# A change to a kernel

A Trainium2 kernel in raw Bass. Each change is traced through the code before it is run; then its result is given, and at the end why.

## The inputs

From the reference program:

~~~python
kernel_name = 'mk_adaln_attn_ffn_d1_seqx_r8_9083c5'
~~~

The reference program's inputs, by name, type and shape:

~~~text
x: float32 [64, 32, 128]
cond_1024: float32 [64, 128]
mask_Bx1x1xS_ff0: float32 [64, 1, 1, 32]
L0_cond_c_attn_w: float32 [128, 384]
L0_cond_c_attn_b: float32 [384]
L0_cond_c_proj_w: float32 [128, 128]
L0_cond_c_proj_b: float32 [128]
L0_cond_uk_w: float32 [128, 128]
L0_cond_uk_b: float32 [128]
L0_cond_uv_w: float32 [128, 128]
L0_cond_uv_b: float32 [128]
L0_attn_q_proj_w: float32 [128, 128]
L0_attn_k_proj_w: float32 [128, 128]
L0_attn_v_proj_w: float32 [128, 128]
L0_attn_b_proj_w: float32 [4, 128]
L0_attn_q_conv_w: float32 [128, 4]
L0_attn_k_conv_w: float32 [128, 4]
L0_attn_v_conv_w: float32 [128, 4]
L0_attn_fir_short_w: float32 [4, 32, 7]
L0_attn_fir_long_w: float32 [4, 32, 31]
L0_attn_alpha: float32 [4, 1]
L0_attn_gmix_w1: float32 [256, 128]
L0_attn_gmix_b1: float32 [256]
L0_attn_gmix_w2: float32 [16, 256]
L0_attn_gmix_b2: float32 [16]
L0_attn_o_norm_w: float32 [32]
L0_attn_o_proj_w: float32 [128, 128]
L0_cond2_WQ_w: float32 [128, 1024]
L0_cond2_WQ_b: float32 [1024]
L0_cond2_WK_w: float32 [128, 1024]
L0_cond2_WK_b: float32 [1024]
L0_cond2_WV_w: float32 [128, 1024]
L0_cond2_WV_b: float32 [1024]
L0_cond2_WO_w: float32 [1024, 128]
L0_cond2_WO_b: float32 [128]
L0_ffn_router_w: float32 [8, 128]
L0_ffn_router_b: float32 [8]
L0_ffn_fc1_w: float32 [8, 512, 128]
L0_ffn_fc1_b: float32 [8, 512]
L0_ffn_fc2_w: float32 [8, 128, 512]
L0_ffn_fc2_b: float32 [8, 128]
L0_ffn_layer_scale: float32 [8, 128]
~~~

## The kernel

This version passes the check below. Parts that the changes do not touch are left out, as marked.

~~~python
import numpy as np
import concourse.bass as bass
from concourse import mybir
from contextlib import ExitStack
NB, L, D = 64, 32, 128
N = NB * L
P = 128
T = N // P
J = P // L
CH = 4
NC = N // CH
H1, D1 = 16, 8
G1 = 4
K1 = L + 1
H2, D2 = 4, 32
DS = 24
H3, D3 = 16, 64
C3 = H3 * D3 // P
K3 = L + 2
E, HID = 8, 512
HC = HID // P
CAP = int(1.2 * (N // E + 1))
SLOTS = E * CAP
TH, NH = T // 2, N // 2
AREA_A = 15200
AREA = AREA_A + 19744
XROWS = SLOTS + 2 * N
SCOLS = -(-SLOTS // P)
YROWS = 3 * N + SLOTS
PADW = L + 3
NEG = -1e30
# ... lines 32 to 38 stand in the diff
           ("bpT", H2), ("gw1T", 2 * D), ("gw2T", 2 * H1), ("opT", D), ("wq3", C3 * P), ("wk3", C3 * P),
           ("wv3", C3 * P), ("wo3", C3 * P), ("rwT", E),
           ("cwq", 4), ("cwk", 4), ("cwv", 4),
           ("firs", 7), ("firl", 31), ("gb1", 2), ("onw", 1), ("bq3", C3), ("bk3", C3), ("bv3", C3), ("bo3", 1),
           ("fb1", E * HC), ("fb2", E), ("lsc", E),
           ("gb2r", H1), ("alphar", 4), ("rbr", E)]
def offsets(fields):
    at, out = 0, {}
    for name, width in fields:
        out[name] = (at, width)
        at += width
    return out, at
def program(nc, xT, w, cst, mask, fc1, fc2, xscr, yscr, nscr, vscr, uscr, zscr, out):
    fp32, i32 = mybir.dt.float32, mybir.dt.int32
    ALU, ACT, AX = mybir.AluOpType, mybir.ActivationFunctionType, mybir.AxisListType
    wo, WW = offsets(WEIGHTS)
    co, CW = offsets(CONSTS)
    ctx = ExitStack()
    with ctx:
        def sb(name, cols, parts=P, dt=fp32):
            return ctx.enter_context(nc.sbuf_tensor(name, [parts, cols], dt))
        def sem(name):
            return ctx.enter_context(nc.semaphore(name))
        W = sb("W", WW)
        Cn = sb("Cn", CW)
        XT = sb("XT", N)
        hT = sb("hT", N)
        Z2 = sb("Z2", T * P, 64)
        kimg = sb("kimg", NB)
        vimg = sb("vimg", NB)
        ak3 = sb("ak3", C3 * NB)
        av3 = sb("av3", C3 * NB)
        SM = sb("SM", 2464)
        AR = sb("AR", AREA)
        PS = ctx.enter_context(nc.psum_tensor("PS", [P, 8, 512], fp32))
        def wt(name, a=0, b=None):
            o, n = wo[name]
            return W[:, o + a:o + (n if b is None else b)]
        def cs(name, a=0, b=None):
            o, n = co[name]
            return Cn[:, o + a:o + (n if b is None else b)]
        def ar(at, n, parts=P):
            return AR[0:parts, at:at + n]
        small_at = [0]
        def small(n):
            a = small_at[0]
            small_at[0] += n
            return SM[:, a:a + n]
        ident = cs("ident")
        def br(at, n):
            return AR[:, AREA_A + at:AREA_A + at + n]
        def bank(i, cols=512, at=0):
            return PS[:, i, at:at + cols]
        Qd = ar(0, 4096).rearrange("p (g n) -> p g n", g=G1)
        K0 = ar(4096, 1056).rearrange("p (g t k) -> p g t k", g=G1, t=TH)
# ... lines 94 to 115 left out
        g1T = br(0, 2 * NH).rearrange("p (m n) -> p m n", m=2)
        fl = br(2240, NH).rearrange("p (b l) -> p b l", b=NB // 2)
        O = br(3360, NH).rearrange("p (t h c) -> p t h c", t=TH, h=H2)
        OS = br(4384, NH).rearrange("p (t h c) -> p t h c", t=TH, h=H2)
        OT = br(5408, NH)
        VB = br(6432, NH).rearrange("p (h t c) -> p h t c", h=H2, t=TH)
        PN = br(6432, NH).rearrange("p (i k) -> p i k", i=L)
        U = br(7456, NH).rearrange("p (i c) -> p i c", i=L)
        prod = [br(8480 + NH * i, NH).rearrange("p (b l) -> p b l", b=NB // 2) for i in range(2)]
        DV = br(8480, 3 * NH).rearrange("p (t r c) -> p t r c", t=TH, r=3)
        DD = br(2240, NH).rearrange("p (t h c) -> p t h c", t=TH, h=H2)
        fs = br(10528, NH).rearrange("p (b l) -> p b l", b=NB // 2)
        GN = br(11552, 2048).rearrange("p (h t n) -> p h t n", h=H2, t=TH)
        tmpU = br(11552, 31 * L).rearrange("p (i c) -> p i c", i=31)
        tmpP = br(8480, 31 * (D2 - DS)).rearrange("p (i c) -> p i c", i=31)
        UT = br(12576, NH).rearrange("p (h t c) -> p h t c", h=H2, t=TH)
        GA = br(13600, 2048).rearrange("p (h t n) -> p h t n", h=H2, t=TH)
        BR = br(15648, 4096).rearrange("p (t r h c) -> p t r h c", t=TH, r=4, h=H2)
        beta, nk, nq, cf1, cf2 = (small(TH * H2).rearrange("p (h t) -> p h t", h=H2) for _ in range(5))
        gate, mu, sd, bmx = (small(TH * 16).rearrange("p (t r h) -> p t r h", t=TH, r=4) for _ in range(4))
        lmx, oms = (small(TH * 4).rearrange("p (t h) -> p t h", t=TH) for _ in range(2))
        qs = ar(0, 1024).rearrange("p (c n) -> p c n", c=C3)
        kpl = ar(1024, 1024).rearrange("p (c n) -> p c n", c=C3)
        kx3 = ar(2048, 2176).rearrange("p (c j h k) -> p c j h k", c=C3, j=J, h=2)
        kt3 = ar(4224, 1024)
        Sc = ar(5248, 544).rearrange("p (h k) -> p h k", h=H3)
        P3 = ar(5792, 544).rearrange("p (h k) -> p h k", h=H3)
        Pn3 = ar(6336, 512)
        PTc = ar(6848, 512)
        PTd = ar(7360, 1024).rearrange("p (h i q) -> p h i q", h=H3, i=2)
        aT3 = ar(8384, 1024).rearrange("p (c n) -> p c n", c=C3)
        Pie3 = ar(9408, 64).rearrange("p (j h) -> p j h", j=J)
        PiT3 = AR[0:64, 9472:9600]
        YT = ar(9600, 128)
        EZ = ar(12304, SCOLS * (D + 1)).rearrange("p (a c) -> p a c", a=SCOLS)
        Y = ar(10240, T * (D + 1)).rearrange("p (t c) -> p t c", t=T)
        FW = br(0, 8192).rearrange("p (e s n) -> p e s n", e=E, s=2)
        mx3, sm3, rs3 = small(H3), small(H3), small(H3)
        LG = small(T * E).rearrange("p (t e) -> p t e", t=T)
        lm = small(T)
        OH = small(2 * T * E).rearrange("p (s t e) -> p s t e", s=2, t=T)
        tq = small(T * E).rearrange("p (t e) -> p t e", t=T)
        tv = small(2 * T).rearrange("p (s t) -> p s t", s=2)
        tk = small(2 * T).rearrange("p (s t) -> p s t", s=2)
        vl = small(2 * T).rearrange("p (s t) -> p s t", s=2)
        tot, run_, pos_ = (small(T * E) for _ in range(3))
        carry, add = small(E), small(E)
        pown, keep, slot, sidx, gidx = (small(2 * T) for _ in range(5))
        sI, gI = (small(2 * T).bitcast(i32) for _ in range(2))
        XG = ar(0, 6 * (D + 1)).rearrange("p (r s c) -> p r s c", r=2, s=3)
        XGT = ar(776, 2 * CAP).rearrange("p (r n) -> p r n", r=2)
        GH = ar(776 + 2 * CAP, 2 * HC * CAP).rearrange("p (r m n) -> p r m n", r=2, m=HC)
        YE = ar(776 + 10 * CAP, 2 * CAP).rearrange("p (r n) -> p r n", r=2)
        YO = ar(776 + 12 * CAP, 768).rearrange("p (r s c) -> p r s c", r=2, s=3)
# ... lines 170 to 176 stand in the diff
        s_img, s_imgsb = sem("img_ps"), sem("img_sb")
        s_qp, s_kp, s_qsw, s_ksw = sem("q_ps"), sem("k_ps"), sem("q_swz"), sem("k_swz")
        s_zero, s_k00 = sem("zeroed"), sem("k_img_slot")
        s_vie, s_z1p, s_z1 = sem("vie"), sem("z1_ps"), sem("z1_sb")
        s_ak, s_ak3, s_z2p, s_z2s, s_z2d, s_z2 = sem("ak_ps"), sem("ak_sb"), sem("z2_ps"), sem("z2_sb"), sem("z2_dram"), sem("z2_in")
        s_mk = sem("mask_sum")
        a_kx, a_s, a_s1, a_mx, a_s3, a_p, a_pn, a_xr = (sem(f"a_{n}") for n in ("kx", "s", "s1", "mx", "s3", "p", "pn", "xr"))
        a_pie, a_t, a_pt, a_v, a_vt, a_vx, a_pv, a_at, a_h, a_hs = (
            sem(f"a_{n}") for n in ("pie", "t", "pt", "v", "vt", "vx", "pv", "at", "h", "hs"))
        ch_v, ch_p = sem("dve_chain"), sem("pool_chain")
        b_full, b_free = [sem(f"b_full{i}") for i in range(2)], [sem(f"b_free{i}") for i in range(2)]
        (b_pad, b_cv, b_silu, b_qm, b_qa, b_sq, b_coef, b_vb, b_gsc, b_vd, b_u0, b_nd, b_pn, b_solved, b_ud,
         b_fm, b_fa, b_fl, b_st, b_dev, b_dd, b_ddsq, b_dsq, b_std, b_stds, b_ee, b_exp, b_wts, b_mixp, b_mix, b_osq, b_ors, b_on,
         b_utm) = (sem(f"b_{n}") for n in (
             "pad cv silu qm qa sq coef vb gsc vd u0 nd pn solved ud fm fa fl st dev dd ddsq dsq std stds ee exp wts "
             "mixp mix osq ors on utm").split())
        (c_q, c_qs, c_k, c_ks, c_kx, c_t, c_ts, c_s, c_s1, c_mx, c_s3, c_p, c_pn, c_ptc, c_pie, c_ptd, c_pit, c_pits, c_pv, c_at,
         c_y, c_ys, c_yt, c_ytm, c_lg, c_zero) = (sem(f"c_{n}") for n in (
             "q qs k ks kx t ts s s1 mx s3 p pn ptc pie ptd pit pits pv at y ys yt ytm lg zero").split())
        (d_ex, d_exps, d_oh, d_cum, d_slot, d_sc, d_xt, d_xts, d_f1, d_f1s, d_f2, d_ye, d_yt, d_yts, d_x1t, d_x1s, d_out, d_fin,
         d_xz, d_fw, d_zt, d_yz, d_di) = (sem(f"d_{n}") for n in (
             "ex exps oh cum slot sc xt xts f1 f1s f2 ye yt yts x1t x1s out fin xz fw zt yz di").split())
        d_xg, d_yd = [sem(f"d_xg{r}") for r in range(2)], [sem(f"d_yd{r}") for r in range(2)]
        d_ga = [sem(f"d_ga{c}") for c in range(CH)]
        block = ctx.enter_context(nc.Block())
        USES = []
        for half in range(2):
            USES += [(half, n, c) for n in "vkq" for c in range(2)] + [(half, n, 0) for n in ("vt0", "vt1", "beta", "nk", "nq")]
            USES += [(half, "gn", h) for h in range(H2)] + [(half, "ga", h) for h in range(H2)]
            USES += [(half, "g1", n) for n in range(4)] + [(half, "g2", 0)] + [(half, n, c) for n in ("fs", "fl") for c in range(2)]
            USES += [(half, "o", n) for n in range(4)] + [(half, "ot", c) for c in range(2)] + [(half, "op", c) for c in range(2)]
        def use(half, name, n=0):
            i = USES.index((half, name, n))
            return 6 + i % 2, b_full[i % 2], b_free[i % 2], i // 2 + 1
        def await_full(eng, *u):
            b, full, _, n = use(*u)
            eng.wait_ge(full, n)
            return b
        QB, KB = (0, 5, 6, 6), (1, 2, 7, 7)
        def await_freed(eng, *u):
            _, _, free, n = use(*u)
            eng.wait_ge(free, n)
        def freed(ins, *u):
            ins.then_inc(use(*u)[2], 1)
        def diagonal(eng, t):
            eng.wait_ge(c_ptc, t + 1)
            if t >= 1:
                eng.wait_ge(c_pv, t)
            eng.tensor_tensor(PTd, PTc.rearrange("p (h o q) -> p h o q", h=H3, o=1).broadcast_to([P, H3, 2, L]),
                              cs("jm2").rearrange("p (o i u) -> p o i u", o=1, u=1).broadcast_to([P, H3, 2, L]), ALU.mult).then_inc(c_ptd, 1)
        @block.sync
        def _(sp):
            sp.dma_start(W[:, 0:wo["qpT"][0]], w[:, 0:wo["qpT"][0]]).then_inc(s_w, 16)
            for c in range(2):
# ... lines 231 to 275 left out
            for e in range(E):
                if e >= 2:
                    sp.wait_ge(d_di, e - 1)
                for s, (a, b) in enumerate(RPARTS):
# ... lines 280 to 290 left out
        def _(pool):
# ... lines 292 to 376 left out
                for t in range(TH):
                    pool.tensor_tensor(DV[:, t].rearrange("p r (h c) -> p (r h) c", h=H2), BR[:, t, 0:3].rearrange("p r h c -> p (r h) c"),
                                       mu[:, t, 0:3].rearrange("p r (h o) -> p (r h) o", o=1).broadcast_to([P, 12, D2]), ALU.subtract).then_inc(b_dev, 1)
            def mix(half):
                pool.wait_ge(b_wts, half + 1)
                for g in range(2):
                    v = BR[:, 4 * g:4 * g + 4, 0:1]
                    pool.tensor_tensor(v.rearrange("p t r h c -> p t (r h) c"), v.rearrange("p t r h c -> p t (r h) c"),
                                       gate[:, 4 * g:4 * g + 4, 0:1].rearrange("p t r (h o) -> p t (r h) o", o=1).broadcast_to([P, 4, H2, D2]), ALU.mult).then_inc(b_mixp, 1)
            def zero3():
                pool.wait_ge(a_h, T)
                pool.wait_ge(a_s, T)
                pool.memset(kx3, 0.0).then_inc(c_zero, 1)
                pool.memset(EZ[:, :, 0:D], 0.0).then_inc(d_zt, 1)
                pool.tensor_copy(EZ[:, :, D], cs("empty")).then_inc(d_zt, 1)
                pool.tensor_copy(Y[:, :, D], cs("tok")).then_inc(c_zero, 1)
            def shift3(t):
                pool.wait_ge(c_mx, t + 1)
                pool.tensor_tensor(Sc, Sc, mx3.rearrange("p (h o) -> p h o", o=1).broadcast_to([P, H3, K3]), ALU.subtract).then_inc(c_s3, 1)
            def diag3(t):
                diagonal(pool, t)
            def tile3(t, pieces=()):
                if 1 <= t <= TH:
                    diag3(t - 1)
                if t < T:
                    shift3(t)
                for piece in pieces:
                    piece(1)
            def scatter(s, a, b):
                for t in range(a, b):
                    pool.indirect_dma_start(out=xscr, out_offset=bass.IndirectOffsetOnAxis(ap=sI[:, s * T + t:s * T + t + 1], axis=0),
                                            in_=Y[:, t, :], in_offset=None).then_inc(d_sc, 16)
            repeat(0)
            pool.wait_ge(s_am, 16 * J)
            pool.tensor_tensor(Mk[:, :, :], Mk[:, :, :], cs("nonc").rearrange("p (o k) -> p o k", o=1).broadcast_to([P, T, K1]), ALU.add).then_inc(s_mk, 1)
            expand(0)
            for t in range(TH + 2):
                tile1(t)
            PIECES = ((), (lambda h: q_sum(h, 1, 3),), (lambda h: q_sum(h, 3, 4), lambda h: short_sum(h, 1, 3)), (v_scaled, couplings, lambda h: short_sum(h, 3, 5)),
                      (lambda h: short_sum(h, 5, 7), lambda h: solve(h, 0, 4)), (lambda h: solve(h, 4, 12),), (lambda h: solve(h, 12, L - 1),), (deviations,))
            for piece in PIECES[0]:
                piece(0)
            for i in range(1, TH - 1):
                tile1(TH + 1 + i, PIECES[i])
            tile1(T)
            for piece in PIECES[-1]:
                piece(0)
            mix(0)
            zero3()
            for piece in PIECES[0]:
                piece(1)
            for t in range(TH - 1):
                tile3(t, PIECES[t + 1])
            tile3(TH - 1)
# ... lines 431 to 438 stand in the diff
                            pool.wait_ge(c_zero, 2)
# ... lines 440 to 450 stand in the diff
                pool.wait_ge(d_di, e + 1)
                pool.wait_ge(d_yts, e + 1)
                for s, (a, b) in enumerate(RPARTS):
                    pool.indirect_dma_start(out=yscr, out_offset=bass.IndirectOffsetOnAxis(ap=gI[0:b - a, 3 * e + s:3 * e + s + 1], axis=0),
                                            in_=YO[0:b - a, e % 2, s, :], in_offset=None).then_inc(d_yd[e % 2], 16)
        @block.tensor
        def _(pe):
            mm = pe.matmul
            def q_proj(n):
                pe.wait_ge(s_x[n], 16)
                mm(bank(QB[n]), wt("wqkv", 0, D), XT[:, n * NC:(n + 1) * NC], start=True, stop=True).then_inc(s_qp, 1)
            def k_proj(n):
                mm(bank(KB[n]), wt("wqkv", D, 2 * D), XT[:, n * NC:(n + 1) * NC], start=True, stop=True).then_inc(s_kp, 1)
            pe.wait_ge(s_w, 16)
            mm(bank(4, NB), wt("ukT"), wt("condT"), start=True, stop=True)
            mm(bank(4, NB, NB), wt("uvT"), wt("condT"), start=True, stop=True).then_inc(s_img, 1)
            for n in range(2):
                q_proj(n)
                k_proj(n)
            def image_projected():
                pe.wait_ge(s_vie, 1)
                for t in range(T):
                    if t % 4 == 0 and t >= 8:
                        pe.wait_ge(s_z1, t // 4 - 1)
                    ins = mm(PS[0:64, 6 + (t // 4) % 2, (t % 4) * P:(t % 4 + 1) * P], vie[:, J * t:J * t + J, :], wt("cproj"), start=True, stop=True)
                    if t % 4 == 3:
                        ins.then_inc(s_z1p, 1)
            def image_values():
                pe.wait_ge(s_wb, 16)
                pe.wait_ge(s_z1, 4)
                for i, name in enumerate(("wk3", "wv3")):
                    for c in range(C3):
                        ins = mm(bank(6 + i, NB, NB * c), wt(name, c * P, (c + 1) * P), wt("condT"), start=True, stop=True)
                ins.then_inc(s_ak, 1)
            def image_output(r):
                pe.wait_ge(s_ak3, 2)
                if r:
                    pe.wait_ge(s_z2s, 1)
                for i in range(8):
                    h = 8 * r + i
                    o = 64 * (h % 2)
                    ins = mm(PS[0:64, 6 + (h % 2), (i // 2) * P:(i // 2 + 1) * P], av3[o:o + 64, (h // 2) * NB:(h // 2 + 1) * NB],
                             wt("wo3", (h // 2) * P, (h // 2 + 1) * P)[o:o + 64], start=True, stop=True)
                ins.then_inc(s_z2p, 1)
            def scores(t):
                pe.wait_ge(a_kx, t + 1)
                pe.wait_ge(s_qsw, 16 * (t // 4 + 1))
                if t:
                    pe.wait_ge(a_s1, 2 * t)
                for g in range(G1):
                    ins = mm(PS[:, g // 2, (g % 2) * 132:(g % 2 + 1) * 132], Qd[:, g, (t % TH) * P:(t % TH + 1) * P],
                             Kx[:, t % 2, g].rearrange("p h k -> p (h k)"), start=True, stop=True)
                ins.then_inc(a_s, 1)
            def v_rows(t):
# ... lines 505 to 558 left out
            def take(half, name, n=0):
                b, _, free, count = use(half, name, n)
                if count > 1:
                    pe.wait_ge(free, count - 1)
# ... lines 563 to 697 left out
                pe.wait_ge(c_ys, t + 1)
                pe.transpose(bank(5, P), YT, ident)
                mm(bank(5, E, P), YT, wt("rwT"), start=True, stop=True).then_inc(c_yt, 1)
            def tile3(t, pieces=()):
                if t < T:
                    if t % (T // CH) == 0:
                        await_freed(pe, t // TH, "op", t // 4 % 2)
                    if t >= 1:
                        pe.wait_ge(c_ts, 2 * t)
                    proj3(t, "wq3", c_q)
                    proj3(t, "wk3", c_k)
                if t >= 1:
                    image3(t - 1)
                    weigh3(t - 1)
                if t < T:
                    keys3(t)
                    scores3(t)
                if t >= 1:
                    output3(t - 1)
                for piece in pieces:
                    piece(1)
                if t >= 1:
                    turn3(t - 1)
            for t in range(TH):
                tile1(t)
                if t == 0:
                    image_projected()
                    image_values()
                if t in (1, 3):
                    image_output(t // 2)
            PIECES = ((proj,), (v_turn,), (lambda h: norms(h, 1),), (lambda h: norms(h, 0), couplings), (readings,), (gates, filters_turn), (), (read_out,))
            for t in range(TH, TH + 2):
                tile1(t)
            for piece in PIECES[0]:
                piece(0)
            for i in range(1, TH - 1):
                tile1(TH + 1 + i, PIECES[i])
            for t in range(T, T + 2):
                tile1(t)
            read_out(0)
            out_proj(0)
            pe.wait_ge(s_z2, 16)
            for piece in PIECES[0]:
                piece(1)
            for t in range(TH - 1):
                tile3(t, PIECES[t + 1] if t < TH - 2 else ())
            read_out(1)
            tile3(TH - 1)
            out_proj(1)
            def count(k, s, a, b):
                pe.wait_ge(d_oh, k + 1)
                ohf = OH[:, s, a:b].rearrange("p t e -> p (t e)")
                bk, c0 = (1 if s else 6), a * E
                mm(bank(bk, (b - a) * E, c0), cs("before"), ohf, start=True, stop=True)
# ... lines 752 to 762 stand in the diff
                for i in range(4):
# ... lines 764 to 770 stand in the diff
                if e:
                    pe.wait_ge(d_xts, e)
                for s, (a, b) in enumerate(RPARTS):
                    ins = pe.transpose(bank(0, b - a, a), XG[0:b - a, e % 2, s, 0:D], cs("ident")[0:b - a, 0:b - a])
                ins.then_inc(d_xt, 1)
            def hidden(e):
                pe.wait_ge(d_xts, e + 1)
                for m in range(HC):
                    if e:
                        pe.wait_ge(d_f1s, HC * (e - 1) + m + 1)
                    mm(bank(1 + m, CAP), FW[:, e, 0, m * P:(m + 1) * P], XGT[:, e % 2], start=True, stop=True).then_inc(d_f1, 1)
            def result(e):
                if e:
                    pe.wait_ge(d_ye, e)
                for m in range(HC):
                    pe.wait_ge(d_f1s, HC * e + m + 1)
                    ins = mm(bank(5, CAP), FW[:, e, 1, m * P:(m + 1) * P], GH[:, e % 2, m], start=(m == 0), stop=(m == HC - 1))
                ins.then_inc(d_f2, 1)
            def rows_out(e):
                pe.wait_ge(d_ye, e + 1)
                if e:
                    pe.wait_ge(d_yts, e)
                for s, (a, b) in enumerate(RPARTS):
                    ins = pe.transpose(PS[0:b - a, 6, s * P:(s + 1) * P], YE[:, e % 2, a:b], ident)
                ins.then_inc(d_yt, 1)
            rows_in(0)
            for e in range(E):
                hidden(e)
                if e < E - 1:
                    rows_in(e + 1)
                if e:
                    rows_out(e - 1)
                result(e)
            rows_out(E - 1)
        @block.scalar
        def _(act):
            A = act.activation
            act.wait_ge(s_w, 16)
            act.wait_ge(s_img, 1)
            A(kimg[:, :], bank(4, NB), ACT.Identity, bias=wt("ukb")).then_inc(s_imgsb, 1)
            A(vimg[:, :], bank(4, NB, NB), ACT.Identity, bias=wt("uvb")).then_inc(s_imgsb, 1)
            def k_swizzle(n):
                act.wait_ge(s_kp, n + 1)
                kps = bank(KB[n]).rearrange("p (t j n) -> p t j n", j=J, n=L)
                if n >= 2:
                    act.wait_ge(a_kx, 4 * (n - 1))
                s = 4 * (n % 2)
                for g in range(G1):
                    for j in range(J):
                        A(K0[32 * j:32 * j + 32, g, s:s + 4, 1:K1], kps[32 * g:32 * g + 32, :, j, :], ACT.Identity,
                          bias=wt("bk1")[32 * g:32 * g + 32]).then_inc(s_ksw, 1)
            def softexp(t):
                act.wait_ge(a_s3, t + 1)
                if t >= 2:
                    act.wait_ge(a_pie, t - 1)
# ... lines 826 to 1027 left out
            for t in range(TH, T + 1):
                tile3(t)
                for k, (a, b) in enumerate(ROUTES):
# ... lines 1031 to 1038 left out
        def _(dve):
# ... lines 1040 to 1334 left out
                link(dve.tensor_reduce(lm[:, a:b], LG[:, a:b], AX.X, ALU.max))
                dve.tensor_tensor(LG[:, a:b], LG[:, a:b], by_expert(lm, a, b), ALU.subtract).then_inc(d_ex, 1)
            def by_expert(x, a, b):
                return x[:, a:b].rearrange("p (t o) -> p t o", o=1).broadcast_to([P, b - a, E])
            def picks(k, a, b):
                rk = cs("rank").rearrange("p (o e) -> p o e", o=1).broadcast_to([P, b - a, E])
                l, q, m = LG[:, a:b], tq[:, a:b], lm[:, a:b]
                dve.wait_ge(d_exps, k + 1)
                link(dve.tensor_reduce(m, l, AX.X, ALU.add))
                link(dve.reciprocal(m, m))
                link(dve.tensor_tensor(l, l, by_expert(lm, a, b), ALU.mult))
                for s in range(2):
                    link(dve.tensor_reduce(tv[:, s, a:b], l, AX.X, ALU.max))
                    link(dve.tensor_tensor(q, l, by_expert(tv[:, s], a, b), ALU.is_equal))
                    link(dve.tensor_tensor(q, q, rk, ALU.mult))
                    link(dve.tensor_reduce(tk[:, s, a:b], q, AX.X, ALU.max))
                    link(dve.tensor_tensor(OH[:, s, a:b], rk, by_expert(tk[:, s], a, b), ALU.is_equal))
                    if s == 0:
                        link(dve.scalar_tensor_tensor(out=l, in0=OH[:, 0, a:b], scalar=-4.0, in1=l, op0=ALU.mult, op1=ALU.add))
                link(dve.tensor_tensor(m, tv[:, 0, a:b], tv[:, 1, a:b], ALU.add))
                link(dve.tensor_scalar(m, m, EPS, None, ALU.add))
                link(dve.reciprocal(m, m))
                link(dve.tensor_tensor(tv[:, :, a:b], tv[:, :, a:b], m.rearrange("p (o t) -> p o t", o=1).broadcast_to([P, 2, b - a]), ALU.mult))
                link(dve.tensor_scalar(vl[:, :, a:b], tv[:, :, a:b], EPS, None, ALU.is_gt))
                for s in range(2):
                    ins = dve.tensor_tensor(OH[:, s, a:b], OH[:, s, a:b], by_expert(vl[:, s], a, b), ALU.mult)
                ins.then_inc(d_oh, 1)
            def place(k, s, a, b):
                n = b - a
                bk, c0 = (1 if s else 6), a * E
                dve.wait_ge(d_cum, k + 1)
                tt, rn, ps = (x[:, 0:E * n] for x in (tot, run_, pos_))
                pt = ps.rearrange("p (t e) -> p t e", e=E)
                link(dve.tensor_copy(tt.rearrange("p (e t) -> p e t", e=E), bank(bk, n * E, c0 + T * E).rearrange("p (t e) -> p e t", e=E)))
                link(dve.tensor_tensor_scan(out=rn, data0=cs(f"seg{n}"), data1=tt, initial=0.0, op0=ALU.mult, op1=ALU.add))
                link(dve.tensor_tensor(rn, rn, tt, ALU.subtract))
                link(dve.tensor_tensor(pt, rn.rearrange("p (e t) -> p t e", e=E), bank(bk, n * E, c0).rearrange("p (t e) -> p t e", e=E), ALU.add))
                link(dve.tensor_tensor(pt, pt, carry.rearrange("p (o e) -> p o e", o=1).broadcast_to([P, n, E]), ALU.add))
                if s == 0:
                    link(dve.tensor_reduce(add, tt.rearrange("p (e t) -> p e t", e=E), AX.X, ALU.add))
                    dve.tensor_tensor(carry, carry, add, ALU.add)
                u = slice(s * T + a, s * T + b)
                link(dve.tensor_tensor(pt, pt, OH[:, s, a:b], ALU.mult))
                link(dve.tensor_reduce(pown[:, u], pt, AX.X, ALU.add))
                link(dve.tensor_tensor(pt, OH[:, s, a:b], cs("ebase").rearrange("p (o e) -> p o e", o=1).broadcast_to([P, n, E]), ALU.mult))
                link(dve.tensor_reduce(slot[:, u], pt, AX.X, ALU.add))
                link(dve.tensor_scalar(keep[:, u], pown[:, u], float(CAP), None, ALU.is_lt))
                link(dve.tensor_tensor(keep[:, u], keep[:, u], vl[:, s, a:b], ALU.mult))
                link(dve.tensor_tensor(slot[:, u], slot[:, u], pown[:, u], ALU.add))
                link(dve.tensor_tensor(slot[:, u], slot[:, u], keep[:, u], ALU.mult))
                link(dve.tensor_scalar(pown[:, u], keep[:, u], -1.0, 1.0, ALU.mult, ALU.add))
                link(dve.tensor_tensor(sidx[:, u], pown[:, u], cs("dummy", s * T + a, s * T + b), ALU.mult))
                link(dve.tensor_tensor(sidx[:, u], sidx[:, u], slot[:, u], ALU.add))
                dve.tensor_copy(sI[:, u], sidx[:, u]).then_inc(d_slot, 1)
                link(dve.tensor_tensor(tv[:, s, a:b], tv[:, s, a:b], keep[:, u], ALU.mult))
# ... lines 1390 to 1396 stand in the diff
                    if t == b + 1:
# ... lines 1398 to 1409 stand in the diff
            def rows_in(e):
                dve.wait_ge(d_xt, e + 1)
                if e >= 2:
                    dve.wait_ge(d_ye, e - 1)
                dve.tensor_copy(XGT[:, e % 2], bank(0, CAP)).then_inc(d_xts, 1)
                g = gidx[:, 3 * e:3 * e + 3]
                link(dve.tensor_scalar(g, cs("slotix"), carry[:, e:e + 1], float(N), ALU.is_ge, ALU.mult))
                for s, (a, b) in enumerate(RPARTS):
                    ins = dve.tensor_tensor(g[0:b - a, s:s + 1], g[0:b - a, s:s + 1], XG[0:b - a, e % 2, s, D:D + 1], ALU.add)
                link(ins)
                dve.tensor_copy(gI[:, 3 * e:3 * e + 3], g).then_inc(d_di, 1)
            def result(e):
                dve.wait_ge(d_f2, e + 1)
                link(dve.tensor_scalar(YE[:, e % 2], bank(5, CAP), wt("fb2", e, e + 1), wt("lsc", e, e + 1), ALU.add, ALU.mult))
                dve.tensor_tensor(YE[:, e % 2], YE[:, e % 2], XGT[:, e % 2], ALU.add).then_inc(d_ye, 1)
            def rows_out(e):
                dve.wait_ge(d_yt, e + 1)
                if e >= 2:
                    dve.wait_ge(d_yd[e % 2], 16 * 3 * (e // 2))
                for s, (a, b) in enumerate(RPARTS):
                    ins = dve.tensor_copy(YO[0:b - a, e % 2, s, :], PS[0:b - a, 6, s * P:(s + 1) * P])
                ins.then_inc(d_yts, 1)
            rows_in(0)
            for e in range(E):
                if e < E - 1:
                    rows_in(e + 1)
                if e:
                    rows_out(e - 1)
                result(e)
            rows_out(E - 1)
            for c in range(CH):
                dve.wait_ge(d_ga[c], 16 * 2)
                for t in range(4 * c, 4 * c + 4):
                    ins = dve.scalar_tensor_tensor(out=RO[:, t, :], in0=YG[:, 0, t, :], scalar=tv[:, 0, t:t + 1], in1=X1[:, t, :], op0=ALU.mult, op1=ALU.add)
                link(ins)
                for t in range(4 * c, 4 * c + 4):
                    ins = dve.scalar_tensor_tensor(out=RO[:, t, :], in0=YG[:, 1, t, :], scalar=tv[:, 1, t:t + 1], in1=RO[:, t, :], op0=ALU.mult, op1=ALU.add)
                ins.then_inc(d_fin, 1)
def constants():
    p = np.arange(P)
    j, q = p // L, p % L
    f = np.float32
    c = {}
    c["ident"] = np.eye(P)
    c["hm2"] = p[:, None] // D2 == np.arange(H2)[None]
    c["ones"] = np.ones((P, P))
    c["before"] = (p[:, None] < p[None])
    c["hm4"] = (p[:, None] % 32) // D1 == np.arange(4)[None]
    c["hmv"] = (p[:, None] // L == (p[None] % 32) // D1)
    c["hm16"] = p[:, None] // D1 == np.arange(H1)[None]
    c["jm4"] = j[:, None] == np.arange(J)[None]
    c["c01"] = np.arange(K1)[None] <= q[:, None] + 1
    c["nonc"] = -10000.0 * (1 - c["c01"])
    k64 = np.arange(64)
    same = (j[:, None] % 2) == (k64[None] // L)
    c["maskn"] = -1.0 * (same & (k64[None] % L < q[:, None]))
    c["maska"] = 1.0 * (same & (q[:, None] <= k64[None] % L))
    band = np.full((P, K3), NEG)
    band[:, 0] = 0
    band[:, 1:L + 1][np.abs(np.arange(L)[None] - q[:, None]) <= 1] = 0
    band[(q == 0) | (q == L - 1), L + 1] = 0
    c["band"] = band
    c["jm2"] = (j[:, None] % 2) == np.arange(2)[None]
# ... lines 1473 to 1479 stand in the diff
    c["slotix"] = P * np.arange(3)[None] + p[:, None]
    return np.concatenate([c[n].astype(f) for n, _ in CONSTS], axis=1)
def kernel(**inputs):
    import concourse.bacc as bacc
    from concourse.bass_utils import run_bass_kernel_spmd
    i = {k: np.asarray(v) for k, v in inputs.items()}
    col = lambda a: a.reshape(-1, P).T
    row = lambda a: np.broadcast_to(a.reshape(1, -1), (P, a.size))
    order = lambda a: a.reshape(4, H2, -1)[[0, 1, 3, 2]].reshape(a.shape)
    A, G, S, F = "L0_cond_", "L0_attn_", "L0_cond2_", "L0_ffn_"
    w = {
        "wqkv": i[A + "c_attn_w"], "cproj": i[A + "c_proj_w"], "ukT": i[A + "uk_w"].T, "uvT": i[A + "uv_w"].T,
        "condT": i["cond_1024"].T, "qpT": i[G + "q_proj_w"].T, "kpT": i[G + "k_proj_w"].T, "vpT": i[G + "v_proj_w"].T,
        "bpT": i[G + "b_proj_w"].T, "gw1T": i[G + "gmix_w1"].T,
        "gw2T": order(i[G + "gmix_w2"]).T.reshape(2, P, H1).transpose(1, 0, 2).reshape(P, -1), "opT": i[G + "o_proj_w"].T,
        "wq3": i[S + "WQ_w"], "wk3": i[S + "WK_w"], "wv3": i[S + "WV_w"],
        "wo3": i[S + "WO_w"].reshape(C3, P, D).transpose(1, 0, 2).reshape(P, -1), "rwT": i[F + "router_w"].T,
        "bq1": col(i[A + "c_attn_b"][0:D]), "bk1": col(i[A + "c_attn_b"][D:2 * D]), "ukb": col(i[A + "uk_b"]), "uvb": col(i[A + "uv_b"]),
        "cpb": col(i[A + "c_proj_b"]), "cwq": i[G + "q_conv_w"], "cwk": i[G + "k_conv_w"], "cwv": i[G + "v_conv_w"],
        "firs": i[G + "fir_short_w"].reshape(P, -1), "firl": i[G + "fir_long_w"].reshape(P, -1), "gb1": col(i[G + "gmix_b1"]),
        "onw": np.tile(i[G + "o_norm_w"], H2).reshape(P, 1), "bq3": col(i[S + "WQ_b"]), "bk3": col(i[S + "WK_b"]), "bv3": col(i[S + "WV_b"]),
        "bo3": col(i[S + "WO_b"]), "fb1": col(i[F + "fc1_b"]), "fb2": i[F + "fc2_b"].T, "lsc": i[F + "layer_scale"].T,
        "bv1r": row(i[A + "c_attn_b"][2 * D:]), "gb2r": row(order(i[G + "gmix_b2"])), "alphar": row(i[G + "alpha"]), "rbr": row(i[F + "router_b"]),
    }
    for n, width in WEIGHTS:
        assert w[n].shape == (P, width), (n, w[n].shape)
    arrays = {
        "xT": np.ascontiguousarray(i["x"].reshape(N, D).T),
        "w": np.ascontiguousarray(np.concatenate([w[n] for n, _ in WEIGHTS], axis=1)),
        "cst": constants(),
        "mask": np.ascontiguousarray(i["mask_Bx1x1xS_ff0"].reshape(NB, L)),
        "fc1": np.ascontiguousarray(i[F + "fc1_w"].transpose(2, 0, 1)),
        "fc2": np.ascontiguousarray(i[F + "fc2_w"].transpose(2, 0, 1).reshape(HC, P, E, D).transpose(1, 2, 0, 3).reshape(P, E, HID)),
    }
    nc = bacc.Bacc("TRN2", target_bir_lowering=False, num_devices=1)
    f = mybir.dt.float32
    aps = [nc.dram_tensor(k, a.shape, f, kind="ExternalInput").ap() for k, a in arrays.items()]
    scratch = {"xscr": (XROWS, D + 1), "yscr": (YROWS, D), "nscr": (2, P, 1024), "vscr": (2, P, 1024), "uscr": (2, P, 1024), "zscr": (NB, H3, D)}
    aps += [nc.dram_tensor(k, s, f, kind="Internal").ap() for k, s in scratch.items()]
    o = nc.dram_tensor("out", (N, D), f, kind="ExternalOutput").ap()
    program(nc, *aps, o)
    r = run_bass_kernel_spmd(nc, [arrays], core_ids=[0])
    return r.results[0]["out"].reshape(NB, L, D)
~~~

## The check

Each version is built for the chip and then run in the instruction-level simulator with its race detector on. The run must end, and the outputs must be finite and agree with the reference within bounds. A version can fail by a data race, a semaphore race, a deadlock, NaN or inf, wrong values, a read of memory that it has not written, or a refusal by the build. The simulator fills memory that was never written with NaN and refuses most reads of bytes that still belong to an earlier tile. The race detector takes semaphore waits and drains, with what follows from them, as order. Queue order serves between TensorE's matmuls and transposes, except in the row-tile case below; on another engine it does not order a compute instruction's write after an earlier compute instruction's read, whatever the distance. It also counts as data races, when nothing orders them, two engines on one PSUM bank and 32-partition quadrant, reads included; two matmuls from different row tiles of one tiling mode into one bank and quadrant; and two Pool instructions in which different Q7 cores both read or both write the same 16 partitions, the cores being counted from each operand's start partition. A wait on an engine's compute instruction covers its earlier compute instructions. Most reads of SBUF or PSUM bytes last written under another tensor's name are refused, padding included.

## Change 1, to the kernel above

~~~diff
--- before.py
+++ after.py
@@ -32,7 +32,7 @@
 EPS = 1e-9
 CONSTS = [("ident", P), ("hm2", H2), ("ones", P), ("before", P), ("hm4", G1), ("hmv", P), ("hm16", H1),
           ("jm4", J), ("c01", K1), ("nonc", K1), ("maskn", 64), ("maska", 64), ("band", K3), ("jm2", 2),
-          ("rank", E), ("ebase", E), ("dummy", 2 * T), ("seg8", E * 8), ("seg4", E * 4), ("seg16", E * T), ("tok", T), ("empty", SCOLS), ("slotix", 3)]
+          ("rank", E), ("ebase", E), ("dummy", 2 * T), ("seg8", E * 8), ("seg16", E * T), ("tok", T), ("empty", SCOLS), ("slotix", 3)]
 WEIGHTS = [("wqkv", 3 * D), ("cproj", D), ("ukT", D), ("uvT", D), ("condT", NB),
            ("bq1", 1), ("bk1", 1), ("ukb", 1), ("uvb", 1), ("cpb", 1), ("bv1r", D),
            ("qpT", D), ("kpT", D), ("vpT", D),
@@ -170,7 +170,7 @@
         X1 = br(8192, N).rearrange("p (t c) -> p t c", t=T)
         YG = br(10240, 2 * N).rearrange("p (s t c) -> p s t c", s=2, t=T)
         RO = br(14336, N).rearrange("p (t c) -> p t c", t=T)
-        ROUTES = [(0, 8), (8, 12), (12, 16)]
+        ROUTES = [(0, 8), (8, 16)]
         RPARTS = [(0, P), (P, 2 * P), (2 * P, CAP)]
         s_w, s_wb, s_c, s_am = sem("weights_in"), sem("more_weights_in"), sem("consts_in"), sem("mask_in")
         s_x = [sem(f"x{c}_in") for c in range(CH)]
@@ -431,8 +431,8 @@
             mix(1)
             for t in range(TH, T + 1):
                 tile3(t)
-                for k, (a, b) in enumerate(ROUTES[:2]):
-                    at = a + 2 * (t - b - 4) if k == 0 else a + 2 * (t - T)
+                for k, (a, b) in enumerate(ROUTES[:1]):
+                    at = a + 2 * (t - b - 4)
                     if a <= at < b:
                         if k == 0 and at == a:
                             pool.wait_ge(d_xz, 16 * 2)
@@ -440,11 +440,10 @@
                         pool.wait_ge(d_slot, k + 1)
                         pool.wait_ge(c_ytm, b)
                         scatter(0, at, at + 2)
-            scatter(0, ROUTES[1][0] + 2, ROUTES[1][1])
             pool.wait_ge(c_ytm, T)
+            pool.wait_ge(d_slot, 2)
+            scatter(0, *ROUTES[1])
             pool.wait_ge(d_slot, 3)
-            scatter(0, *ROUTES[2])
-            pool.wait_ge(d_slot, 4)
             scatter(1, 0, T)
             pool.wait_ge(d_yz, 16 * 8)
             for e in range(E):
@@ -752,11 +751,11 @@
                 mm(bank(bk, (b - a) * E, c0 + T * E), cs("ones"), ohf, start=True, stop=True).then_inc(d_cum, 1)
             for t in range(TH, T + 1):
                 tile3(t)
-                for k, (a, b) in enumerate(ROUTES[:2]):
+                for k, (a, b) in enumerate(ROUTES[:1]):
                     if t == b + 2:
                         count(k, 0, a, b)
-            count(2, 0, *ROUTES[2])
-            count(2, 1, 0, T)
+            count(1, 0, *ROUTES[1])
+            count(1, 1, 0, T)
             for c in range(CH):
                 if c >= 1:
                     pe.wait_ge(d_x1s, c)
@@ -764,7 +763,7 @@
                     t = 4 * c + i
                     ins = pe.transpose(bank(7, P, i * P), XT[:, t * P:(t + 1) * P], ident)
                 ins.then_inc(d_x1t, 1)
-            pe.wait_ge(d_slot, 4)
+            pe.wait_ge(d_slot, 3)
             pe.wait_ge(d_fw, 32)
             def rows_in(e):
                 pe.wait_ge(d_xg[e % 2], 16 * 3 * (e // 2 + 1))
@@ -1390,7 +1389,7 @@
             link(dve.memset(carry, 0.0))
             for t in range(TH, T + 1):
                 tile3(t)
-                for k, (a, b) in enumerate(ROUTES[:2]):
+                for k, (a, b) in enumerate(ROUTES[:1]):
                     if t == b:
                         dve.wait_ge(c_lg, b)
                         probabilities(a, b)
@@ -1398,12 +1397,12 @@
                         picks(k, a, b)
                     if t == b + 3:
                         place(k, 0, a, b)
-            a, b = ROUTES[2]
+            a, b = ROUTES[1]
             dve.wait_ge(c_lg, T)
             probabilities(a, b)
-            picks(2, a, b)
-            place(2, 0, a, b)
-            place(3, 1, 0, T)
+            picks(1, a, b)
+            place(1, 0, a, b)
+            place(2, 1, 0, T)
             for c in range(CH):
                 dve.wait_ge(d_x1t, c + 1)
                 dve.tensor_copy(X1[:, 4 * c:4 * c + 4, :].rearrange("p t c -> p (t c)"), bank(7)).then_inc(d_x1s, 1)
@@ -1473,7 +1472,7 @@
     c["rank"] = np.broadcast_to(E - np.arange(E), (P, E))
     c["ebase"] = np.broadcast_to(CAP * np.arange(E), (P, E))
     c["dummy"] = SLOTS + P * np.arange(2 * T)[None] + p[:, None]
-    for n in (8, 4, 16):
+    for n in (8, 16):
         c[f"seg{n}"] = np.broadcast_to(np.arange(E * n) % n != 0, (P, E * n))
     c["tok"] = P * np.arange(T)[None] + p[:, None]
     c["empty"] = 2 * N + P * np.arange(SCOLS)[None] + p[:, None]
~~~

### Trace

1. The hunks, in order:
   - `CONSTS` loses `("seg4", E * 4)`, 32 columns of `Cn` and `cst`.
   - `ROUTES` goes from three ranges to `[(0, 8), (8, 16)]`.
   - Pool: the loop serves only route 0. Afterwards come `c_ytm >= T`, `d_slot >= 2`, `scatter(0, 8, 16)`, `d_slot >= 3` and `scatter(1, 0, T)`.
   - PE: in-loop `count` only for route 0, then `count(1, 0, 8, 16)` and `count(1, 1, 0, T)` (banks 6 and 1; `d_oh`, `d_cum`).
   - PE: the gate before the experts becomes `d_slot >= 3`.
   - DVE: in-loop probabilities/picks/place only for route 0, then route 1 after the loop and `place(2, 1, 0, T)`.
   - `constants()` builds seg tables for 8 and 16 only.

2. Sizes. `CAP = int(1.2 * 257)` = 308, `SLOTS` = 2464, T = 16, TH = 8, E = 8. Route 1 has n = 8.

3. Constants. Is any `seg4` reader left? `place` reads `cs(f"seg{n}")` with n = 8, 8 and 16. `seg8` is 64 columns, `seg16` is 128, and the scan's `rn` and `tt` are `0:E * n`, so 64 and 128. `constants()` concatenates by the names in `CONSTS`, and `offsets` derives `CW` from the same list, so host and device layouts shift together. `seg8` is zero where index % 8 == 0, the start of each expert's run of 8 tiles, which fits both (0, 8) and (8, 16).

4. `d_oh`. `picks` increments it once per call: picks(0) gives 1, picks(1) gives 2. `count(k, ...)` waits `k + 1`: count(0) for 1, and both final counts for 2. All are reachable, and the `s = 1` count covers tiles 0..15, whose `OH[:, 1]` was written by both picks. picks(1) is later on DVE than picks(0), so value 2 covers both.

5. `d_cum`. Three counts increment once each: count(0,0), count(1,0), count(1,1), giving 1, 2, 3. `place(0)` waits 1, `place(1,0)` waits 2, `place(2,1)` waits 3. Each wait names the matching matmul, since PE completes matmuls in program order.

6. `d_slot`. Three `place` calls give 1, 2, 3. Pool waits 1 (k = 0 in the loop), then 2, then 3. PE waits 3. No printed line waits for 4. The left-out sync lines are not visible and nothing is claimed about them.

7. `d_ex` / `d_exps`. `probabilities` is called twice, giving `d_ex` 1 and 2. The scalar engine iterates `for k, (a, b) in enumerate(ROUTES)` inside `range(TH, T + 1)`. Its body is left out. Route 1 now ends at b = 16, exactly as the old last route did, so an end-based test selects the same t as for old k = 2. `picks(1)` waits `d_exps >= 2`. The scalar side follows the list length, so the number of increments falls along with the waits.

8. Pool loop by hand, k = 0: `at = 2 * (t - 12)`. t = 8..11 gives negatives, skipped. t = 12 gives 0, with the `d_xz` and `c_zero` waits kept. t = 13, 14, 15 give 2, 4, 6, and t = 16 gives 8, which fails `at < b`. Tiles 0..7 are scattered once each. `scatter(0, 8, 16)` covers 8..15 and `scatter(1, 0, 16)` the rest. `d_sc` still totals 32 * 16, so a wait on the full total keeps its meaning.

9. Does `scatter(0, 8, 16)` read complete data? `Y` tiles are covered by `c_ytm >= T` (16). `sI[:, 8:16]` is written by `dve.tensor_copy(sI[:, u], ...).then_inc(d_slot, 1)` in place(1), with `u = slice(8, 16)`, value 2. For s = 1, `u = slice(16, 32)`, value 3. `Y` lies at 10240..12303 of AR while `XG` and the other expert buffers end at 776 + 12 * 308 + 768 = 5240, so no later writer touches `Y` during the DMAs.

10. Bank 6. count(1,0) writes columns 64..127 and 192..255 (c0 = 64). Can DVE still be reading bank 6 for place(0)? place(0) runs at t = 11 and picks(1) comes after t = 16. `d_oh >= 2` covers the earlier DVE instructions, which closes the pair. place(1) reads bank 6 after `d_cum >= 2`. Meanwhile PE proceeds to bank 1 and then bank 7 only, not bank 6.

11. Bank 1. count(1,1) may run while place(1) reads bank 6; the banks differ. Earlier users of bank 1 on DVE precede picks(1). ScalarE users precede the exponential behind `d_exps 2`, if that activation follows `tile3(16)` as the loop prints it. place(2,1) reads bank 1 and then raises `d_slot` to 3. Only after that does PE run `hidden`, writing banks 1 to 4, and `rows_out`, writing bank 6. No PSUM pair is left unordered.

12. Does one bank hold all columns? s = 1: c0 = 0, 128 columns plus 128 at offset 128, in total 256 of 512 fp32. Each matmul is `start=True, stop=True`, so clearing of written-bits cannot spoil an accumulation.

13. Positions. place(0) adds its per-expert totals to `carry`, and place(1) adds `carry` and then updates it over eight tiles. Formerly the update came after tiles 8..11 and again after 12..15. The exclusive prefix inside the larger segment gives tiles 12..15 the same offset, in integers exact in fp32. Ordering over tokens is unchanged and `pown < CAP` selects the same set. The unlinked `carry` add is followed by `link(dve.tensor_tensor(pt, pt, OH...))`, whose wait covers it before the next place reads `carry`.

14. Scratch reuse: `tt`, `rn`, `ps` have 128 columns each. place(1) uses 64, and place(2) rewrites `tt` after the linked reads and the final `link(... tv ... keep ...)` of place(1). The WAR pairs are ordered.

15. Removed waits. DVE loses, between tiles, `c_lg >= 12`, `d_exps` and `d_cum` for old route 1. PE loses `d_oh >= 2` at t = 14. Pool loses `c_ytm >= 12` and `d_slot >= 2` at t = 16. Could `tile3` have leaned on them? Tiles in the first half and t = 10 run with no DVE routing block beside them, so `tile3` has its own semaphores. The later `c_lg >= T` and `c_ytm >= T` subsume the counts of 12. The tile-3 bodies are left out in part, which leaves a small residue.

16. Deadlock trace after the loop: DVE waits `c_lg` 16 from the finished tiles, raises `d_ex` 2, ScalarE raises `d_exps` 2, picks(1) raises `d_oh` 2, PE raises `d_cum` 2 and 3, and the places raise `d_slot` 2 and 3. PE's bank 7 transposes need only `d_x1s`, which DVE supplies after place(2). PE's first one needs no wait and the others follow DVE's copies. No cycle appears.

17. Weighing: counts, constants and banks all agree. The riskiest new access is count(1,0)'s write to bank 6 followed at once by count(1,1) on bank 1. `pe.wait_ge(d_oh, k + 1)` with k = 1 closes it against earlier DVE reads. The forecast is a pass, with remaining doubt in left-out lines that might name `d_slot` or a route index.

Verdict before the run: it passes the check (chance of passing: 92 in 100).

### Result

The version passed the check.

## Why change 1 passed

A near version read memory that it had not written, or went out of bounds:

~~~text
RuntimeError: Attempt to read data for sbuf tensor SM (id: 15) accessed memory that's uninitialized
~~~

From that version to this one:

~~~diff
--- before.py
+++ after.py
@@ -441,5 +441,4 @@
                         pool.wait_ge(c_ytm, b)
                         scatter(0, at, at + 2)
-            scatter(0, ROUTES[1][0] + 2, ROUTES[1][1])
             pool.wait_ge(c_ytm, T)
             pool.wait_ge(d_slot, 2)
~~~

The easiest break is Pool reading slot indices for tiles 8 to 15 too early. `scatter` takes its row offsets from `sI`, an int32 view of `SM`. Columns 8 to 15 of `sI` are written only by `dve.tensor_copy(sI[:, u], sidx[:, u]).then_inc(d_slot, 1)` in `place(1, 0, a, b)`, which DVE now runs after its tile loop. That raises `d_slot` to 2. The loop on Pool waits only for `d_slot` 1, so `pool.wait_ge(d_slot, 2)` before `scatter(0, *ROUTES[1])` is the line that keeps the change right.

The near version still had `scatter(0, ROUTES[1][0] + 2, ROUTES[1][1])` ahead of that wait. With the new `ROUTES` it means tiles 10 to 15, guarded by `d_slot` 1 alone. The message names `SM` and uninitialized memory; the read is likely `sI[:, 10:11]`. In the kernel before the change the same line covered tiles 10 and 11, and the loop had already waited for `d_slot` 2 at t = 16. The rule comes from the check and the message: each byte of an index such as `sI` must be written before its first read, and here only the code's semaphore count secures that.

The trace in hindsight. The forecast was right. Step 9 decided it: `sI[:, 8:16]` is written by `place(1, 0, a, b)` at `d_slot` 2, and Pool waits for that value. Step 8 gave the matching coverage, tiles 0 to 7 in the loop and 8 to 15 after. Steps 7 and 11 lean on the left-out ScalarE body, and step 15 infers, with DVE's `tile3` and parts of PE's left out, that `tile3` carries its own semaphores. The passing run settles those doubts for the simulator only; a run on a chip is not run. The trace named the bank 6 write as the riskiest access, while the near version shows the index read to be the more fragile one.

To carry over. When work split into ranges is merged and its producer moves later, recompute which elements every remaining consumer line now covers, and check that the semaphore value already waited for reaches the write of each one.
